# A change to a kernel

A Trainium2 kernel in raw Bass. Each change is traced through the code before it is run; then its result is given, and at the end why.

## The inputs

From the reference program:

~~~python
kernel_name = 'mk_hybrid_d1_jaxref_r8_17b80a'
~~~

The reference program's inputs, by name, type and shape:

~~~text
L0_attn_a_x: float32 [8, 256, 128]
L0_attn_a_norm_w: float32 [128]
L0_attn_a_norm_b: float32 [128]
L0_attn_a_W_in: float32 [512, 128]
L0_attn_a_conv_w: float32 [256, 4]
L0_attn_a_conv_b: float32 [256]
L0_attn_a_W_dt: float32 [256, 256]
L0_attn_a_b_dt: float32 [256]
L0_attn_a_W_B: float32 [16, 256]
L0_attn_a_W_C: float32 [16, 256]
L0_attn_a_D: float32 [256]
L0_attn_a_A_log: float32 [256, 16]
L0_attn_a_W_out: float32 [128, 256]
L0_attn_b_W_attn: float32 [128, 384]
L0_attn_b_b_attn: float32 [384]
L0_attn_b_W_proj: float32 [128, 128]
L0_attn_b_b_proj: float32 [128]
L0_ffn_Wr1: float32 [128, 32]
L0_ffn_br1: float32 [32]
L0_ffn_Wr2: float32 [32, 8]
L0_ffn_br2: float32 [8]
L0_ffn_Ws1: float32 [128, 512]
L0_ffn_bs1: float32 [512]
L0_ffn_Ws2: float32 [512, 128]
L0_ffn_bs2: float32 [128]
L0_ffn_We1: float32 [8, 128, 512]
L0_ffn_be1: float32 [8, 512]
L0_ffn_We2: float32 [8, 512, 128]
L0_ffn_be2: float32 [8, 128]
~~~

## The kernel

This version passes the check below. Parts that the changes do not touch are left out, as marked.

~~~python
from contextlib import ExitStack
import math
import concourse.bass as bass
from concourse import mybir
P = 128
F32 = mybir.dt.float32
BF16 = mybir.dt.bfloat16
U32 = mybir.dt.uint32
ALU = mybir.AluOpType
ACT = mybir.ActivationFunctionType
AX_X = mybir.AxisListType.X
def hybrid_block_kernel(nc, t, out):
    B, S, C = t["L0_attn_a_x"].shape
    T = B * S
    NT = T // P
    NCH, CT = 4, NT // 4
    CW = CT * P
    BPC = CW // S
    DI, NS = t["L0_attn_a_A_log"].shape
    KC = t["L0_attn_a_conv_w"].shape[1]
    NE, _, FI = t["L0_ffn_We1"].shape
    NI = FI // P
    RH = t["L0_ffn_Wr1"].shape[1]
    NH, HD = 16, C // 16
    NG, GH = 4, 4
# ... lines 26 to 28 left out
    with ExitStack() as ctx:
        def sb(name, shape, dt=F32):
            return ctx.enter_context(nc.sbuf_tensor(name, shape, dt))
        def sem(name):
            return ctx.enter_context(nc.semaphore(name))
        bank = [ctx.enter_context(nc.psum_tensor(f"bank{i}", [P, 512], F32)) for i in range(8)]
        X = sb("X", [P, NT, C])
        D = sb("D", [P, NT, C])
# ... lines 37 to 39 left out
        arena = sb("arena", [P, 4 * 2 * T])
# ... lines 41 to 71 left out
        BCs = sb("BCs", [P, T], BF16)
# ... lines 73 to 75 left out
        decay = sb("decay", [P, NR, BPC, S])
        xpad_f = xpad[:].rearrange("p s h b t -> p (s h b t)")
        inp = xpad_f[:, 0:NR * CW].rearrange("p (s t) -> p s t", s=NR)
        hst = conv[:].rearrange("p s h t -> p (s h) t")
        Csb = bcr
# ... lines 81 to 87 stand in the diff
        we = sb("we", [P, NE, EW])
        b1n = w_nat[0:NX * NI, 1536:1536 + P]
        b1s = sb("b1s", [P, NI])
        wr1 = sb("wr1", [P, RH])
        wr2 = sb("wr2", [RH, NE])
        br1 = sb("br1", [RH, 1])
        br2 = sb("br2", [P, NE])
        r1 = ybuf[0:RH, :, :]
# ... lines 96 to 104 stand in the diff
        gsum = sb("gsum", [P, NT])
        top8 = sb("top8", [P, NT, 8])
        idx8 = sb("idx8", [P, NT, 8], U32)
        idxf = sb("idxf", [P, NT, 2])
        wk = sb("wk", [P, 4, NT])
        pick = w_nat[:, 1216:1472].rearrange("p (q n e) -> p q n e", q=2, n=NT)
        both = w_nat[:, 256:384].rearrange("p (n e) -> p n e", n=NT)
        tot = w_nat[:, 512:640].rearrange("p (e n) -> p e n", e=NE)
        run = w_nat[:, 640:768].rearrange("p (e n) -> p e n", e=NE)
        more = w_nat[:, 768:896].rearrange("p (e n) -> p e n", e=NE)
        nblk = sb("nblk", [P, NE])
        endb = sb("endb", [P, NE])
# ... lines 117 to 142 stand in the diff
        rb = arena[:, 8320:8448].rearrange("p (h i) -> p h i", h=2 * NH)
        wqk = sb("wqk", [P, 2 * NH, 32])
        bat = arena[0:1, 9888:9888 + 2 * C]
        rope = arena[:, 10144:10400].rearrange("p (q h i) -> p q h i", q=2, h=2 * NH)
        bra = arena[0:1, 8448:8576].rearrange("p (h i) -> p h i", h=2 * NH)
        brb = arena[0:1, 8576:8704].rearrange("p (h i) -> p h i", h=2 * NH)
        sel_f = arena[:, 9728:9728 + 2 * NS]
        cmask_f = arena[:, 9760:9760 + P]
# ... lines 151 to 164 left out
        rden = sb("rden", [P, 2, QT, GH])
        yat = conv_f[:, 2 * S:4 * S].rearrange("p (s q h d) -> p s q h d", s=2, q=QT, h=NH)
        yT = conv_f[:, 4 * S:6 * S].rearrange("p (s t) -> p s t", s=2)
        ld_x = sem("ld_x")
        ld_a = sem("ld_a")
# ... lines 170 to 176 stand in the diff
        st_cp = sem("st_cp")
        st_const = sem("st_const")
        st_A = sem("st_A")
        st_rope = sem("st_rope")
        st_bq = sem("st_bq")
        st_bqc = sem("st_bqc")
        st_qz = sem("st_qz")
        out_done = sem("out_done")
        def chunk(c, n=CT):
            return bass.ds(c * n, n)
        def cols(c, n=CW):
            return bass.ds(c * n, n)
        def bcast(ap, n):
# ... lines 190 to 195 stand in the diff
        def ln_vector(v, k, src, dst):
            s = LN[k]
            nc.vector.tensor_reduce(st_sum[:], src, AX_X, ALU.add).then_inc(s["m"], 1)
            v.wait_ge(s["m"], 1)
            nc.vector.tensor_scalar(st_mean[:], st_sum[:], 1.0 / C, None, ALU.mult).then_inc(s["m"], 1)
            v.wait_ge(s["m"], 2)
            nc.vector.tensor_tensor(dst, src, bcast(st_mean[:], C), ALU.subtract).then_inc(s["c"], 1)
            v.wait_ge(s["q"], 1)
            nc.vector.tensor_reduce(st_sum[:], SQ[:].rearrange("p (n c) -> p n c", c=C), AX_X,
                                    ALU.add).then_inc(s["v"], 1)
# ... lines 206 to 208 left out
        def ln_scalar(a, k, src):
            s = LN[k]
            a.wait_ge(s["c"], 1)
            nc.scalar.activation(SQ[:], src[:].rearrange("p n c -> p (n c)"), ACT.Square).then_inc(s["q"], 1)
# ... lines 213 to 216 left out
        m1_st, m1_tr, m1_xn, m1_xz, m1_xe, m1_ze, m1_cd, m1_cv, m1_xc = (
            sem("m1_" + q) for q in ("st", "tr", "xn", "xz", "xe", "ze", "cd", "cv", "xc"))
        m2_mm, m2_ab, m2_ex, m2_re, m2_hi, m2_r, m2_md, m2_st, m2_ln = (
            sem("m2_" + q) for q in ("mm", "ab", "ex", "re", "hi", "r", "md", "st", "ln"))
        m2_dt, m2_dx, m2_pt, m2_px = (sem("m2_" + q) for q in ("dt", "dx", "pt", "px"))
# ... lines 222 to 231 stand in the diff
        def each_block(engine, step):
            with engine.Fori(0, NB // UB - 1) as i:
                for j in range(UB):
                    step(i, j)
            for j in range(UB):
                step(NB // UB - 1, j)
        def exists(i, j):
            return j < UB or not isinstance(i, int)
        XB, RB = (0, 1, 6, 7), (2, 3, 4, 2)
        def ffn_scalar(a, k, ln):
            f = FS
            ln_scalar(a, ln, D)
# ... lines 244 to 252 stand in the diff
            nc.scalar.activation(wk[:, 1, :], wk[:, 0, :], ACT.Exp, scale=1.0 / 2).then_inc(f["ga"], 1)
            with a.Fori(0, NCH // 2) as i:
                for s in range(2):
                    c = 2 * i + s
                    a.wait_ge(f["l2"], c + 1 + k * RUN["l2"])
                    for b in range(NI):
                        a.wait_ge(f["l1"], c * NI + b + 1 + k * RUN["l1"])
                        nc.scalar.activation(hsT[s][:, b, :], bank[b][:], ACT.Silu,
                                             bias=b1s[:, b:b + 1]).then_inc(f["h"], 1)
            def x_out(i, j):
                a.wait_ge(f["bt"], i * UB + j + 1 + UB + k * RUN["bt"])
                nc.scalar.activation(xbT[:, j % UB, :], bank[j % 2][:, 0:P], ACT.Copy).then_inc(f["bx"], 1)
            def hidden(i, j):
                a.wait_ge(f["wc"], i * UB + j + 1 + k * RUN["wc"])
                a.wait_ge(f["b1"], i * UB + j + 1 + k * RUN["b1"])
# ... lines 268 to 270 left out
                last.then_inc(f["bh"], 1)
            def step(i, j):
                if exists(i, j + 2):
                    x_out(i, j + 2)
                if exists(i, j + 1):
                    hidden(i, j + 1)
            x_out(0, 0)
            x_out(0, 1)
            hidden(0, 0)
# ... lines 280 to 321 stand in the diff
            for c in range(NCH):
                nc.vector.tensor_tensor(D[:, c * CT:(c + 1) * CT, :], D[:, c * CT:(c + 1) * CT, :],
                                        bcast(st_r[:, c * CT:(c + 1) * CT], C), ALU.mult).then_inc(f["st"], 1)
            for c in range(NCH):
                v.wait_ge(f["r1"], c + 1 + k * RUN["r1"])
                if c >= 2:
                    v.wait_ge(f["lg"], c - 1 + k * RUN["lg"])
                nc.vector.tensor_scalar(r1[:, c % 2, :], bank[RB[c]][0:RH, :], br1[:, 0:1], 0.0, ALU.add,
                                        ALU.max).then_inc(f["r1s"], 1)
            g = [k * RUN["g"]]
            def then(ins):
                ins.then_inc(f["g"], 1)
                g[0] += 1
                v.wait_ge(f["g"], g[0])
            logits = bank[5][:, 0:NT * NE].rearrange("p (n e) -> p n e", e=NE)
            v.wait_ge(f["lg"], NCH + k * RUN["lg"])
            then(nc.vector.tensor_tensor(gate[:], logits, br2[:].unsqueeze(1).broadcast_to([P, NT, NE]), ALU.add))
            then(nc.vector.tensor_reduce(gmx[:], gate[:], AX_X, ALU.max))
            nc.vector.tensor_tensor(gex[:], gate[:], bcast(gmx[:], NE), ALU.subtract).then_inc(f["ge"], 1)
            v.wait_ge(f["ga"], 1 + k * RUN["ga"])
# ... lines 342 to 351 left out
            nc.vector.tensor_tensor(wk[:, 0, :], top8[:, :, 1], top8[:, :, 0], ALU.subtract).then_inc(f["ge"], 1)
            v.wait_ge(f["g"], g[0])
            then(nc.vector.tensor_copy(idxf[:], idx8[:, :, 0:2]))
            for q in range(2):
                nc.vector.tensor_tensor(pick[:, q, :, :], iota[:, 0:NE].unsqueeze(1).broadcast_to([P, NT, NE]),
                                        bcast(idxf[:, :, q], NE), ALU.is_equal).then_inc(f["g"], 1)
            g[0] += 2
            v.wait_ge(f["g"], g[0])
            nc.vector.tensor_tensor(both[:], pick[:, 0, :, :], pick[:, 1, :, :], ALU.add).then_inc(f["mk"], 1)
            v.wait_ge(f["ga"], 2 + k * RUN["ga"])
# ... lines 362 to 364 left out
            v.wait_ge(f["pf"], 2 + k * RUN["pf"])
# ... lines 366 to 373 left out
            then(nc.vector.tensor_tensor(begb[:], endb[:], nblk[:], ALU.subtract))
            then(nc.vector.tensor_tensor(run[:], run[:], tot[:], ALU.subtract))
            then(nc.vector.scalar_tensor_tensor(out=more[:], in0=bcast(begb[:], NT), scalar=float(P), in1=run[:],
                                                op0=ALU.mult, op1=ALU.add))
            then(nc.vector.tensor_tensor(posn[:], bank[6][:, 0:NT * NE].rearrange("p (n e) -> p n e", e=NE),
                                         more[:].rearrange("p e n -> p n e"), ALU.add))
            for q in range(2):
                nc.vector.tensor_tensor(pick[:, q, :, :], pick[:, q, :, :], posn[:], ALU.mult).then_inc(f["g"], 1)
# ... lines 382 to 393 stand in the diff
                                        X[:, c * CT:(c + 1) * CT, :], ALU.add).then_inc(f["x"], 1)
            v.wait_ge(f["x"], NCH + 2 + k * RUN["x"])
            nc.vector.tensor_tensor(X[:], X[:], bs2[:].unsqueeze(1).broadcast_to([P, NT, C]), ALU.add)\
                .then_inc(f["x"], 1)
            flat = we[:].rearrange("p e w -> p (e w)")
            def weights(i, j, first=False):
                if not first:
                    v.wait_ge(f["b2"], i * UB + j - 1 + k * RUN["b2"])
                    v.wait_ge(f["by"], i * UB + j + 1 + k * RUN["by"])
# ... lines 403 to 433 stand in the diff
                            v.wait_ge(f["dn"], n + c * CT + 1 + k * RUN["dn"])
                        nc.vector.scalar_tensor_tensor(out=X[:, n, :], in0=yin[:, q, n, :], scalar=wk[:, 3 - q, n:n + 1],
                                                       in1=X[:, n, :], op0=ALU.mult, op1=ALU.add).then_inc(f["dn"], 1)
            v.wait_ge(f["dn"], 2 * NT + k * RUN["dn"])
            assert g[0] == (k + 1) * RUN["g"]
        def ffn_tensor(pe, k):
            f = FS
            for c in range(NCH):
                pe.wait_ge(f["st"], c + 1 + k * RUN["st"])
                for n in range(CT):
                    last = nc.tensor.transpose(bank[XB[c]][:, n * P:(n + 1) * P], D[:, c * CT + n, :], ident[:])
                last.then_inc(f["tr"], 1)
            def hidden_router(c):
                pe.wait_ge(f["xt"], c + 1 + k * RUN["xt"])
                if c == 3:
                    pe.wait_ge(f["r1s"], 1 + k * RUN["r1s"])
                nc.tensor.matmul(bank[RB[c]][0:RH, :], wr1[:], xT[:, c * CW:(c + 1) * CW], start=True, stop=True)\
                    .then_inc(f["r1"], 1)
            def logits(c):
                pe.wait_ge(f["r1s"], c + 1 + k * RUN["r1s"])
                for n in range(CT):
                    at = (c * CT + n) * NE
                    last = nc.tensor.matmul(bank[5][:, at:at + NE], r1[:, c % 2, n * P:(n + 1) * P], wr2[:],
                                            start=True, stop=True)
                last.then_inc(f["lg"], 1)
# ... lines 459 to 465 left out
            def shared1(c):
                for b in range(NI):
                    pe.wait_ge(f["h"], c * NI + b + 1 + k * RUN["h"])
                    nc.tensor.matmul(bank[b][:], w1[:, b * P:(b + 1) * P], xT[:, c * CW:(c + 1) * CW],
                                     start=True, stop=True).then_inc(f["l1"], 1)
            def shared2(c):
                pe.wait_ge(f["h"], c * NI + NI + NI + k * RUN["h"])
                pe.wait_ge(f["x"], c + 1 + k * RUN["x"])
                for n in range(CT):
                    for b in range(NI):
                        last = nc.tensor.matmul(bank[4 + c % 2][:, n * C:(n + 1) * C],
                                                hsT[c % 2][:, b, n * P:(n + 1) * P], w2[:, b, :],
                                                start=(b == 0), stop=(b == NI - 1))
                last.then_inc(f["l2"], 1)
            shared1(0)
            pe.wait_ge(f["mk"], 1 + k * RUN["mk"])
# ... lines 482 to 491 stand in the diff
                pe.wait_ge(f["bx"], i * UB + j + 1 + k * RUN["bx"])
                nc.tensor.transpose(bank[j % 2][:, 0:P], xrow[:, j % UB, 0:C], ident[:]).then_inc(f["bt"], 1)
            def layer1(i, j):
                n = i * UB + j
                pe.wait_ge(f["wc"], n + 1 + k * RUN["wc"])
                pe.wait_ge(f["bx"], n + 1 + 2 + k * RUN["bx"])
                pe.wait_ge(f["bh"], n + 1 + k * RUN["bh"])
                for b in range(NI):
                    last = nc.tensor.matmul(bank[2 + j % 2][:, b * P:(b + 1) * P], wst[j % UB][:, b * P:(b + 1) * P],
                                            xbT[:, j % UB, :], start=True, stop=True)
                last.then_inc(f["b1"], 1)
            def layer2(i, j):
                n = i * UB + j
                pe.wait_ge(f["bh"], n + 1 + 2 + k * RUN["bh"])
                pe.wait_ge(f["by"], n + 3 + k * RUN["by"])
                for b in range(NI):
                    at = FI + NI + b * C
                    last = nc.tensor.matmul(bank[4 + j % 2][:, 0:C], hbT[:, j % UB, b, :], wst[j % UB][:, at:at + C],
                                            start=(b == 0), stop=(b == NI - 1))
                last.then_inc(f["b2"], 1)
            def step(i, j):
                if exists(i, j + 2):
                    turn(i, j + 2)
                if exists(i, j + 1):
                    layer1(i, j + 1)
                layer2(i, j)
# ... lines 518 to 528 left out
        def owners(units, dve):
            n, outs = {"v": 0, "a": 0}, []
            for u in range(units):
                who = "v" if u in dve else "a"
# ... lines 533 to 535 left out
        S_OUT, S_N = owners(16, (SQ0,))
        T_OUT, T_N = owners(16, (0, 1, 4, 5, TV, 8, 9, 11, 12, TP))
        CREDIT = {"sa": S_N["a"] - 9, "ta": T_N["a"] - 1, "tv": T_N["v"] - 1}
        def s_out(b, u):
            who, n = S_OUT[u]
            return AS["s" + who], (b + 1) * S_N[who] + n
        def t_out(b, u):
            who, n = T_OUT[u]
# ... lines 544 to 548 left out
        def exps_done(b, g):
            step, u = s_unit(g, 2)
# ... lines 551 to 560 left out
        def probsT(g, kt):
            qw = S - kt * P
            at = 0 if kt == 0 else GH * S
# ... lines 564 to 566 left out
        def attention_scalar(a):
# ... lines 568 to 608 left out
            def step(b, s, more):
                exps(b, 1)
                pt_out(b, 0)
                if more:
                    x_out(b + 1, 1 - s)
                else:
                    a.wait_ge(*t_out(b, TX - 1))
                    a.sem_inc(f["ta"], 1)
                exps(b, 2)
                o_out(b, 0)
                pt_out(b, 1)
                exps(b, 3)
                o_out(b, 1)
                pt_out(b, 2)
                if more:
                    q_out(b + 1, 1 - s)
                o_out(b, 2)
                if more:
                    k_out(b + 1, 1 - s)
                pt_out(b, 3)
                o_out(b, 3)
                if more:
                    exps(b + 1, 0)
                a.wait_ge(f["yt"], b + 1)
                nc.scalar.activation(yT[:, s, :], bank[4 + TY % 2][:, 0:S], ACT.Copy).then_inc(f["ta"], 1)
# ... lines 634 to 638 left out
        def attention_vector(v):
# ... lines 640 to 644 left out
            def maxima(b, g):
                step, u = s_unit(g, 2)
                v.wait_ge(*exps_done(b if g >= 2 else b - 1, (g - 2) % NG))
                for r, (qt, j0, nj) in enumerate(HQ):
                    v.wait_ge(f["s"], b * 3 * NG + 3 * g + r + 1)
                    sc = bank[s_unit(g, r)[1] % 4][:].rearrange("p (j k) -> p j k", j=nj)
# ... lines 651 to 680 left out
            def step(b, s, more):
                pt_out(b, 0)
                maxima(b, 2)
                pt_out(b, 1)
                maxima(b, 3)
                norm(b, s, 0)
                if more:
                    v_out(b + 1, 1 - s)
                else:
                    v.wait_ge(*t_out(b, 5))
                    v.sem_inc(f["tv"], 1)
                pt_out(b, 2)
                if more:
                    q_out(b + 1, 1 - s)
                norm(b, s, 1)
                pt_out(b, 3)
                norm(b, s, 2)
                if more:
                    maxima(b + 1, 0)
                norm(b, s, 3)
                if more:
                    maxima(b + 1, 1)
                if more and not (isinstance(b, int) and b + 2 >= B):
                    rows_out(b + 2, s)
                v.wait_ge(f["p"], b + 1)
                if isinstance(b, int) or s == 0:
                    v.wait_ge(f["xb"], 1)
                xb = X[:, chunk(b, QT), :]
                nc.vector.tensor_tensor(xb, bank[4 + TP % 2][:, 0:S].rearrange("p (q c) -> p q c", q=QT), xb,
                                        ALU.add).then_inc(f["tv"], 1)
# ... lines 711 to 720 left out
        def attention_tensor(pe):
            f = AS
            def scores(b, s, g):
                for r, (qt, j0, nj) in enumerate(HQ):
                    step, u = s_unit(g, r)
# ... lines 726 to 736 left out
            def transposes(b, s, g):
                for r, (qt, kt) in enumerate(((0, 0), (1, 0), (1, 1))):
                    if r < 2:
                        step, u = s_unit(g, (0, 2)[r])
# ... lines 741 to 756 left out
            def o_transposes(b, s, g):
                pe.wait_ge(f["oe"], b * NG + g + 1 + 1)
                pe.wait_ge(f["y"], b * NG + g + 1)
                for qt in range(QT):
                    at = (g % 2) * S + qt * P
# ... lines 762 to 787 left out
            def step(b, s, more):
                transposes(b, s, 0)
                scores(b, s, 2)
                if more:
                    x_transposes(b + 1, 1 - s)
                pv(b, s, 0)
                transposes(b, s, 1)
                scores(b, s, 3)
                o_transposes(b, s, 0)
                pv(b, s, 1)
                if more:
                    values(b + 1, 1 - s)
                transposes(b, s, 2)
                if more:
                    project(b + 1, 1 - s, SQ0, f["q"], 0)
                o_transposes(b, s, 1)
                pv(b, s, 2)
                if more:
                    project(b + 1, 1 - s, SK0, f["k"], NH)
                transposes(b, s, 3)
                o_transposes(b, s, 2)
                pv(b, s, 3)
                if more:
                    scores(b + 1, 1 - s, 0)
                o_transposes(b, s, 3)
                if more:
                    scores(b + 1, 1 - s, 1)
                pe.wait_ge(f["y"], b * NG + NG + 1)
                pe.wait_ge(*t_free(b, TY))
                for q in range(QT):
                    last = nc.tensor.transpose(bank[4 + TY % 2][:, q * P:(q + 1) * P],
                                               yat[:, s, q, :, :].rearrange("p h d -> p (h d)"), ident[:])
                last.then_inc(f["yt"], 1)
                pe.wait_ge(*t_out(b, TY))
                for q in range(QT):
                    last = nc.tensor.matmul(bank[4 + TP % 2][:, q * P:(q + 1) * P], yT[:, s, q * P:(q + 1) * P],
                                            wpj[:], start=True, stop=True)
                last.then_inc(f["p"], 1)
# ... lines 826 to 834 left out
        def _(sp):
            xv = t["L0_attn_a_x"].rearrange("b (q p) c -> p (b q) c", p=P)
            for c in range(NCH):
                sp.dma_start(X[:, c * CT:(c + 1) * CT, :], xv[:, c * CT:(c + 1) * CT, :]).then_inc(ld_x, 16)
            def load(key, s, dst, src, **how):
                sp.dma_start(dst, src, **how).then_inc(s, 16)
                n_ld[key] += 16
# ... lines 842 to 857 left out
            sp.wait_ge(st_wbc, 1)
# ... lines 859 to 874 left out
            for e in range(NE):
                load("f", ld_f, we[:, e, FI + NI:EW - C].rearrange("p (i c) -> p i c", c=C),
                     t["L0_ffn_We2"][e].rearrange("(i p) c -> p i c", p=P))
                load("f", ld_f, we[:, e, EW - C:EW], t["L0_ffn_be2"][e].partition_broadcast(P))
            load("f", ld_f, wr1[:], t["L0_ffn_Wr1"])
            load("f", ld_f, wr2[:], t["L0_ffn_Wr2"])
            load("f", ld_f, br1[:], t["L0_ffn_br1"].rearrange("(p a) -> p a", a=1))
            load("f", ld_f, br2[:], t["L0_ffn_br2"].partition_broadcast(P))
# ... lines 883 to 890 stand in the diff
            for c in range(NCH):
                sp.wait_ge(FS["dn"], 2 * (c + 1) * CT + RUN["dn"])
                sp.dma_start(ov[:, c * CT:(c + 1) * CT, :], X[:, c * CT:(c + 1) * CT, :]).then_inc(out_done, 16)
            sp.wait_ge(out_done, 16 * NCH)
        LOADED_A, LOADED_F, LOADED_B = n_ld["a"], n_ld["f"], n_ld["b"]
# ... lines 896 to 908 stand in the diff
            nc.gpsimd.memset(xpad[:], 0.0).then_inc(st_zero, 1)
            nc.gpsimd.memset(decay[:, :, :, 0:1], 0.0).then_inc(st_zero, 1)
            pool.wait_ge(st_wbc, 1)
            nc.gpsimd.memset(wqk[:], 0.0).then_inc(st_zero, 1)
# ... lines 913 to 919 left out
            nc.gpsimd.tensor_copy(cmask[:].rearrange("p (j k) -> p j k", k=P),
                                  cmask_f.unsqueeze(1).broadcast_to([P, 512 // P, P])).then_inc(st_const, 1)
            pool.wait_ge(ld_b, LOADED_B)
            n = 0
            for w, wa, wb, o in ((wat[:, 0:2 * C], ra, rb, wqk[:, :, 0:HD]),
# ... lines 925 to 929 left out
                for first, second, op in ((0, 1, ALU.subtract), (1, 0, ALU.add)):
                    nc.gpsimd.tensor_tensor(wa, pair[:, :, :, first], cos, ALU.mult).then_inc(st_rope, 1)
                    nc.gpsimd.tensor_tensor(wb, pair[:, :, :, second], sin, ALU.mult).then_inc(st_rope, 1)
                    n += 2
                    pool.wait_ge(st_rope, n)
                    nc.gpsimd.tensor_tensor(turned[:, :, :, first], wa, wb, op).then_inc(st_rope, 1)
# ... lines 936 to 945 left out
            with pool.Fori(0, NCH) as c:
                for n in range(NS):
                    pool.wait_ge(m3_cs, c * NS + n + 1 + 2)
                    for h in range(2):
                        k = 2 * n + h
                        pool.wait_ge(m3_sc, c * 2 * NS + k + 1 + NR)
                        nc.gpsimd.tensor_tensor(hst[:, k % NR, :], hst[:, k % NR, :], Csb[:, n % 2, :],
                                                ALU.mult).then_inc(m3_hc, 1)
            pool.wait_ge(m3_x, 2 * NCH)
            nc.gpsimd.memset(arena[:, 0:8192], 0.0).then_inc(st_qz, 1)
# ... lines 956 to 961 left out
        def _(act):
# ... lines 963 to 969 left out
            act.sem_inc(FS["bx"], 2)
            act.sem_inc(FS["bh"], 2)
# ... lines 972 to 1001 left out
            with act.Fori(0, NCH // 2) as i:
                for s in range(2):
# ... lines 1004 to 1011 left out
                    nc.scalar.activation(BCs[:, cols(c)], bank[4 + s][:], ACT.Copy).then_inc(m2_hi, 1)
# ... lines 1013 to 1026 left out
            with act.Fori(0, NCH) as c:
                act.wait_ge(st_A, 2)
                for n in range(NS):
                    act.wait_ge(m3_cb, c * NS + n + 1)
                    act.wait_ge(m3_hc, c * 2 * NS + 2 * n + 2)
                    nc.scalar.activation(Csb[:, n % 2, :], bank[2 + n % 2][:], ACT.Copy).then_inc(m3_cs, 1)
# ... lines 1033 to 1043 left out
            ffn_scalar(act, 1, "lnf1")
        @block.vector
        def _(v):
            v.sem_inc(m1_cv, 4)
            v.sem_inc(m2_re, 4)
            v.sem_inc(m2_r, 2)
            v.sem_inc(m3_sc, NR)
            v.sem_inc(m3_b, 4)
            v.sem_inc(m3_ya, 2)
            v.sem_inc(FS["x"], 2)
            v.sem_inc(FS["by"], UB)
            v.sem_inc(FS["bd"], UB)
            v.sem_inc(AS["tv"], CREDIT["tv"])
            v.sem_inc(AS["y"], 1)
            v.wait_ge(ld_x, 16 * NCH)
            ln_vector(v, "ln0", X[:], U[:])
            nc.vector.tensor_tensor(U[:], U[:], bcast(st_r[:], C), ALU.mult).then_inc(LN["ln0"]["r"], 1)
            v.wait_ge(LN["ln0"]["r"], 2)
            ln_vector(v, "ln1", U[:], D[:])
            for n, dst in enumerate((winT[:].rearrange("p a b -> p (a b)"), wdtT[:].rearrange("p a b c -> p (a b c)"),
                                     wboT[:].rearrange("p a b -> p (a b)"))):
                v.wait_ge(st_tr, n + 1)
                nc.vector.tensor_copy(dst, bank[n][:, 0:dst.shape[1]]).then_inc(st_cp, 1)
            v.wait_ge(ld_a, LOADED_A)
            with v.Fori(0, NCH // 2) as i:
                for s in range(2):
                    c = 2 * i + s
                    v.wait_ge(m1_tr, c + 1)
                    nc.vector.tensor_tensor(stage[:, s, :, :], D[:, chunk(c), :], bcast(st_r[:, chunk(c)], C),
                                            ALU.mult).then_inc(m1_st, 1)
                for s in range(2):
                    c = 2 * i + s
                    for k in range(KC):
                        for h in range(2):
                            src = xpad[:, s, h, :, k:k + S]
                            dst = conv[:, s, h, :].rearrange("p (b t) -> p b t", b=BPC)
                            if k == 0:
                                v.wait_ge(m1_xe, 2 * c + h + 1 + 4)
                                v.wait_ge(m1_xc, 2 * c + h + 1)
                                nc.vector.tensor_scalar(dst, src, cw[:, h, 0:1], cb[:, h:h + 1], ALU.mult,
                                                        ALU.add).then_inc(m1_cd, 1)
# ... lines 1085 to 1090 left out
            nc.vector.tensor_copy(b1s[:], bank[7][:, 0:NI]).then_inc(st_cp, 1)
# ... lines 1092 to 1096 left out
            nc.vector.tensor_scalar(Am[:], Am[:], -1.0, None, ALU.mult).then_inc(st_A, 1)
# ... lines 1098 to 1129 left out
            def scan(c, k, last=False):
# ... lines 1131 to 1137 left out
                nc.vector.tensor_tensor_scan(hst[:, k % NR, :], decay[:, k % NR, :, :].rearrange("p b t -> p (b t)"),
                                             inp[:, k % NR, :], 0.0, ALU.mult, ALU.add).then_inc(m3_sc, 1)
            def gate_y(c):
                for h in range(2):
                    v.wait_ge(m3_ns, c * 2 * NS + 2 * NS - 1 + h + NR)
                    nc.vector.scalar_tensor_tensor(out=ybuf[:, h, :], in0=xc[:, h, cols(c)], scalar=Dv[:, h:h + 1],
                                                   in1=bank[4 + h][:], op0=ALU.mult, op1=ALU.add).then_inc(m3_ya, 1)
# ... lines 1145 to 1148 left out
            def residual(c):
                v.wait_ge(m3_o, c + 1)
                nc.vector.tensor_tensor(U[:, chunk(c), :], bank[6][:].rearrange("p (n c) -> p n c", c=C),
                                        U[:, chunk(c), :], ALU.add).then_inc(m3_x, 1)
# ... lines 1153 to 1165 left out
                        gate_y(c)
                    if k == TURN - 1:
                        residual(c)
            for k in range(TURN, 2 * NS):
                scan(NCH - 1, k, last=k == 2 * NS - 1)
# ... lines 1171 to 1176 stand in the diff
            ffn_vector(v, 1, "lnf1")
        @block.tensor
        def _(pe):
            pe.sem_inc(m1_tr, 2)
            pe.sem_inc(m3_ns, NR)
            pe.sem_inc(FS["l2"], 2)
            pe.sem_inc(FS["bt"], UB)
            pe.sem_inc(FS["b2"], 2)
            pe.sem_inc(AS["t"], 6)
            pe.sem_inc(AS["o"], 2)
            pe.sem_inc(AS["ot"], 2)
# ... lines 1188 to 1203 left out
            with pe.Fori(0, NCH // 2) as i:
# ... lines 1205 to 1210 left out
                for s in range(2):
                    c = 2 * i + s
                    pe.wait_ge(m1_xn, c + 1)
                    for e in range(4):
                        if e < 2:
                            dst = bank[2 * s + e]
                            pe.wait_ge(m1_xe, 2 * c + e + 1)
                        else:
                            dst = bank[4 + e - 2]
                            pe.wait_ge(m1_ze, 2 * c + e - 2 + 1)
                        nc.tensor.matmul(dst[:], winT[:, e, :], xnT[:, s, :], start=True, stop=True).then_inc(m1_xz, 1)
            pe.wait_ge(m1_xn, NCH)
            pe.wait_ge(ld_f, LOADED_F)
            nc.tensor.transpose(bank[7][:, 0:NX * NI], b1n, ident[0:NX * NI, 0:NX * NI]).then_inc(st_tr, 1)
# ... lines 1225 to 1277 left out
            with pe.Fori(0, NCH - 1) as c:
                for n in range(1, NS):
                    sum_state(c, n)
                sum_state(c + 1, 0)
                project_y(c)
# ... lines 1283 to 1288 stand in the diff
            ffn_tensor(pe, 1)
_OUTS = [((8, 256, 128), "float32")]
def _constants():
    import numpy as np
    P, NS, NE, NH, HD = 128, 16, 8, 16, 8
    k = np.arange(P)
    sel = ((k[:, None] % 32 == np.arange(2 * NS)[None, :]) & (k[:, None] < 96)).astype(np.float32)
    mask = np.where(k[None, :] > k[:, None], -1e30, 0.0).astype(np.float32)
    theta = 1.0 / 10000.0 ** (np.arange(0, HD, 2, dtype=np.float32) / HD)
    ang = np.arange(NH, dtype=np.float32)[:, None] * theta[None, :].astype(np.float32)
    scale = np.concatenate([np.full((NH, 1), 1.0 / np.sqrt(HD)), np.ones((NH, 1))])
    rope = np.stack([np.tile(f(ang), (2, 1)) * scale for f in (np.cos, np.sin)]).astype(np.float32)
    return {
        "c_ident": np.eye(P, dtype=np.float32), "c_sel": sel, "c_mask": mask,
# ... lines 1303 to 1309 stand in the diff
    import numpy as _np
    import concourse.bacc as _bacc
    from concourse import mybir as _mybir
    from concourse.bass_utils import run_bass_kernel_spmd as _run
# ... lines 1314 to 1319 left out
    shape, dtype = _OUTS[0]
# ... lines 1321 to 1324 left out
~~~

## The check

Each version is built for the chip and then run in the instruction-level simulator with its race detector on. The run must end, and the outputs must be finite and agree with the reference within bounds. A version can fail by a data race, a semaphore race, a deadlock, NaN or inf, wrong values, a read of memory that it has not written, or a refusal by the build. The simulator fills memory that was never written with NaN and refuses most reads of bytes that still belong to an earlier tile.

## Change 1, to the kernel above

~~~diff
--- before.py
+++ after.py
@@ -81,7 +81,6 @@
         ybuf = xnT
         NB, UB = -(-((2 * T + NE * (P - 1)) // P) // 4) * 4, 4
         EW = FI + NI + NI * C + C
-        SW = C + 1
         w1 = sb("w1", [P, FI])
         w2 = sb("w2", [P, NI, C])
         bs2 = sb("bs2", [P, C])
@@ -96,9 +95,11 @@
         tri = sb("tri", [P, P])
         ones = sb("ones", [P, P])
         iota = sb("iota", [P, NB])
+        starts = sb("starts", [P, NB + 1])
+        lanes = sb("lanes", [P, P])
         iotaP = sb("iotaP", [P, NT])
         fresh = sb("fresh", [P, NE, NT])
-        dest = sb("dest", [P, 2, NT])
+        dest = sb("dest", [P, 2 * NT])
         gate = w_nat[:, 0:128].rearrange("p (n e) -> p n e", n=NT)
         gex = w_nat[:, 128:256].rearrange("p (n e) -> p n e", n=NT)
         gmx = sb("gmx", [P, NT])
@@ -117,26 +118,32 @@
         begb = sb("begb", [P, NE])
         posn = w_nat[:, 384:512].rearrange("p (n e) -> p n e", n=NT)
         slotf = sb("slotf", [P, 2, NT])
-        slot = sb("slot", [P, 2, NT], U32)
+        blk = sb("blk", [P, 2 * NT])
+        lane = sb("lane", [P, 2 * NT])
         past = w_nat[:, 896:1216].rearrange("p (b e) -> p b e", b=NB)
         ebf = sb("ebf", [P, NB])
         eb = sb("eb", [P, NB], mybir.dt.int32)
-        hole = sb("hole", [P, SW])
-        pay = arena[:, 8192:8192 + 2 * NT * SW].rearrange("p (q n w) -> p q n w", q=2, n=NT)
+        who = sb("who", [P, 3, NB])
         yin = arena[:, 8192:8192 + 2 * NT * C].rearrange("p (q n c) -> p q n c", q=2, n=NT)
-        at = 8192 + 2 * NT * SW
-        wst = [arena[:, a:a + EW] for a in (at, at + EW, 8192, 8192 + EW)]
-        at += 2 * EW
-        xrow = arena[:, at:at + UB * SW].rearrange("p (s w) -> p s w", s=UB)
-        at += UB * SW
+        lane1 = arena[:, 8192:8192 + 2 * NT * P].rearrange("p (n j) -> p n j", j=P)
+        at = 8192 + 2 * NT * P
+        reach = arena[:, at:at + 2 * NT * (NB + 1)].rearrange("p (n b) -> p n b", b=NB + 1)
+        at += 2 * NT * (NB + 1)
+        blk1 = arena[:, at:at + 2 * NT * NB].rearrange("p (n b) -> p n b", b=NB)
+        at += 2 * NT * NB
+        wst = [arena[:, 8192 + u * EW:8192 + (u + 1) * EW] for u in range(UB)]
+        assert 8192 + UB * EW <= at
+        xrow = arena[:, at:at + UB * C].rearrange("p (s w) -> p s w", s=UB)
+        at += UB * C
         xbT = arena[:, at:at + UB * P].rearrange("p (s w) -> p s w", s=UB)
         assert at + UB * P <= 16384
         hbT = conv[:].rearrange("p s h t -> p (s h t)").rearrange("p (s i t) -> p s i t", s=UB, i=NI)
         hsT = [decay[:].rearrange("p r b t -> p (r b t)").rearrange("p (i t) -> p i t", i=NI),
                xpad_f[:, 0:NI * CW].rearrange("p (i t) -> p i t", i=NI)]
         yrow = bcr[:].rearrange("p s t -> p (s t)")[:, 0:UB * C].rearrange("p (s c) -> p s c", s=UB)
+        trow = sb("trow", [P, UB], U32)
         drow = sb("drow", [P, UB], U32)
-        slots = [nc.dram_tensor(f"slots{k}", [NB * P, SW], F32).ap() for k in range(2)]
+        rows_x = [nc.dram_tensor(f"rows_x{k}", [T, C], F32).ap() for k in range(2)]
         results = nc.dram_tensor("results", [2 * T, C], F32).ap()
         wat = sb("wat", [P, 3 * C])
         ra = arena[:, 8192:8320].rearrange("p (h i) -> p h i", h=2 * NH)
@@ -170,7 +177,6 @@
         ld_f = sem("ld_f")
         ld_b = sem("ld_b")
         n_ld = {"x": 0, "a": 0, "f": 0, "b": 0}
-        st_hole = sem("st_hole")
         st_zero = sem("st_zero")
         st_wbc = sem("st_wbc")
         st_tr = sem("st_tr")
@@ -190,6 +196,7 @@
             return ap.unsqueeze(ap.ndim).broadcast_to(list(ap.shape) + [n])
         act_steps = sem("act_steps")
         pool_steps = sem("pool_steps")
+        dve_steps = sem("dve_steps")
         def apart(engine, steps=act_steps):
             engine.sem_inc(steps, 1)
         LN = {k: {q: sem(f"{k}_{q}") for q in ("m", "c", "q", "v", "s", "r")} for k in ("ln0", "ln1", "lnf0", "lnb", "lnf1")}
@@ -222,10 +229,10 @@
         m3_a, m3_bb, m3_cb, m3_cs, m3_b, m3_sc, m3_hc, m3_ns, m3_ya, m3_y, m3_o, m3_x = (
             sem("m3_" + q) for q in ("a", "bb", "cb", "cs", "b", "sc", "hc", "ns", "ya", "y", "o", "x"))
         FS = {q: sem(f"f_{q}") for q in (
-            "st", "tr", "xt", "r1", "r1s", "lg", "g", "ge", "ga", "mk", "pf", "ix", "eb", "py", "pd", "sc",
-            "l1", "h", "l2", "x", "ld0", "ld1", "ld2", "ld3", "bt", "bx", "wc", "b1", "bh", "b2", "by", "bd", "so0", "so1", "so2", "so3", "dn")}
-        RUN = dict(st=NCH, tr=NCH, xt=NCH, r1=NCH, r1s=NCH, lg=NCH, g=2 * NT + 26, ge=2, ga=2, mk=1, pf=2, ix=1, eb=1,
-                   py=2, pd=2, sc=16 * 2 * NT, l1=NCH * NI, h=NCH * NI, l2=NCH, x=NCH + 1, ld=16 * (NB // UB + 2), bt=NB, bx=NB, wc=NB,
+            "st", "tr", "xt", "r1", "r1s", "lg", "g", "ge", "ga", "mk", "pf", "nx", "bk", "lo", "ic", "wh", "eb", "xw", "ft",
+            "l1", "h", "l2", "x", "ld0", "ld1", "ld2", "ld3", "bt", "bx", "wc", "b1", "bh", "b2", "by", "bd", "so0", "so1", "so2", "so3", "yl0", "yl1", "yl2", "yl3", "dn")}
+        RUN = dict(st=NCH, tr=NCH, xt=NCH, r1=NCH, r1s=NCH, lg=NCH, g=2 * NT + 32, ge=2, ga=2, mk=1, pf=2, nx=2 * NT + 1, bk=2, lo=4, ic=1, wh=1, eb=1,
+                   xw=16 * NCH, ft=NB, l1=NCH * NI, h=NCH * NI, l2=NCH, x=NCH + 1, ld=16 * NB // UB, yl=32, bt=NB, bx=NB, wc=NB,
                    b1=NB, bh=NB, b2=NB, by=NB, bd=NB, so=16 * NB // UB, dn=2 * NT)
         AS = {q: sem(f"a_{q}") for q in ("st", "tr", "q", "k", "v", "s", "m", "sa", "sv", "t", "ta", "tv", "o", "oe",
                                          "ot", "rd", "y", "yt", "p", "xb")}
@@ -244,9 +251,6 @@
             for c in range(NCH):
                 a.wait_ge(f["tr"], c + 1 + k * RUN["tr"])
                 nc.scalar.activation(xT[:, cols(c)], bank[XB[c]][:], ACT.Copy).then_inc(f["xt"], 1)
-            a.wait_ge(f["st"], NCH + k * RUN["st"])
-            for q in range(2):
-                nc.scalar.activation(pay[:, q, :, 0:C], D[:], ACT.Copy).then_inc(f["py"], 1)
             a.wait_ge(f["ge"], 1 + k * RUN["ge"])
             nc.scalar.activation(gex[:], gex[:], ACT.Exp).then_inc(f["ga"], 1)
             a.wait_ge(f["ge"], 2 + k * RUN["ge"])
@@ -280,42 +284,40 @@
             each_block(a, step)
         def ffn_pool(p, k):
             f = FS
-            p.wait_ge(LN["lnf0" if k == 0 else "lnf1"]["r"], 1)
-            for q in range(2):
-                nc.gpsimd.tensor_copy(pay[:, q, :, C], dest[:, q, :]).then_inc(f["pd"], 1)
-            for u in range(UB):
-                p.wait_ge(f[f"so{u}"], 16 + k * RUN["so"])
-            p.wait_ge(f["py"], 2 + k * RUN["py"])
-            p.wait_ge(f["pd"], 2 + k * RUN["pd"])
-            p.wait_ge(f["ix"], 1 + k * RUN["ix"])
-            for n in range(NT):
-                for q in range(2):
-                    nc.gpsimd.indirect_dma_start(slots[k], bass.IndirectOffsetOnAxis(ap=slot[:, q, n:n + 1], axis=0),
-                                                 pay[:, q, n, :], None).then_inc(f["sc"], 16)
-            with p.Fori(0, NB // UB) as i:
-                for u in range(UB):
-                    n = i * UB + u
-                    p.wait_ge(f["by"], n + 1 + UB + k * RUN["by"])
-                    apart(p, pool_steps)
-                    nc.gpsimd.indirect_dma_start(results, bass.IndirectOffsetOnAxis(ap=drow[:, u:u + 1], axis=0),
-                                                 yrow[:, u, :], None, bounds_check=2 * T - 1,
-                                                 oob_is_err=False).then_inc(f[f"so{u}"], 16)
+            def gather(i, j, first=False):
+                it = i + j // UB
+                if not first:
+                    p.wait_ge(f["bt"], i * UB + j + 1 + k * RUN["bt"])
+                p.wait_ge(f["ft"], i * UB + j + 1 + k * RUN["ft"])
+                apart(p, pool_steps)
+                nc.gpsimd.indirect_dma_start(xrow[:, j % UB, :], None, rows_x[k],
+                                             bass.IndirectOffsetOnAxis(ap=trow[:, j % UB:j % UB + 1], axis=0))\
+                    .then_inc(f[f"ld{j % UB}"], 16)
+            def step(i, j):
+                if exists(i, j + UB):
+                    gather(i, j + UB)
+                p.wait_ge(f["by"], i * UB + j + 1 + UB + k * RUN["by"])
+                apart(p, pool_steps)
+                nc.gpsimd.indirect_dma_start(results, bass.IndirectOffsetOnAxis(ap=drow[:, j:j + 1], axis=0),
+                                             yrow[:, j, :], None, bounds_check=2 * T - 1,
+                                             oob_is_err=False).then_inc(f[f"so{j}"], 16)
+            p.wait_ge(f["xw"], (k + 1) * RUN["xw"])
+            for j in range(UB):
+                gather(0, j, first=True)
+            each_block(p, step)
         def ffn_sync(sp, k):
             f = FS
-            sp.wait_ge(f["sc"], 16 * 2 * NT + k * RUN["sc"])
-            with sp.Fori(0, NB // UB) as i:
-                for u in range(UB):
-                    n = i * UB + u
-                    sp.wait_ge(f["bt"], n + 1 + k * RUN["bt"])
-                    sp.wait_ge(f["bd"], n + 1 + k * RUN["bd"])
-                    sp.dma_start(xrow[:, u, :], slots[k][bass.ds(n * P, P), :]).then_inc(f[f"ld{u}"], 16)
+            xv = rows_x[k].rearrange("(n p) c -> p n c", p=P)
+            for c in range(NCH):
+                sp.wait_ge(f["st"], c + 1 + k * RUN["st"])
+                sp.dma_start(xv[:, c * CT:(c + 1) * CT, :], D[:, c * CT:(c + 1) * CT, :]).then_inc(f["xw"], 16)
             for u in range(UB):
                 sp.wait_ge(f[f"so{u}"], 16 * (NB // UB) + 16 + k * RUN["so"])
             yv = results.rearrange("(q n p) c -> p q n c", q=2, p=P)
             for c in range(NCH):
                 for q in range(2):
                     sp.dma_start(yin[:, q, c * CT:(c + 1) * CT, :],
-                                 yv[:, q, c * CT:(c + 1) * CT, :]).then_inc(f[f"ld{c}"], 16)
+                                 yv[:, q, c * CT:(c + 1) * CT, :]).then_inc(f[f"yl{c}"], 16)
         def ffn_vector(v, k, ln):
             f = FS
             ln_vector(v, ln, X[:], D[:])
@@ -382,12 +384,32 @@
             g[0] += 2
             v.wait_ge(f["g"], g[0])
             then(nc.vector.tensor_reduce(slotf[:], pick[:], AX_X, ALU.add))
-            nc.vector.tensor_copy(slot[:], slotf[:]).then_inc(f["ix"], 1)
+            at = slotf[:].rearrange("p q n -> p (q n)")
+            then(nc.vector.tensor_tensor(reach, bcast(at, NB + 1), starts[:].unsqueeze(1).broadcast_to([P, 2 * NT, NB + 1]),
+                                         ALU.is_ge))
+            nc.vector.tensor_reduce(blk[:], reach, AX_X, ALU.add).then_inc(f["bk"], 1)
+            nc.vector.tensor_tensor(blk1, reach[:, :, 0:NB], reach[:, :, 1:NB + 1], ALU.subtract).then_inc(f["nx"], 1)
+            v.wait_ge(f["bk"], 1 + k * RUN["bk"])
+            nc.vector.scalar_tensor_tensor(out=lane[:], in0=blk[:], scalar=-float(P), in1=at, op0=ALU.mult,
+                                           op1=ALU.add).then_inc(f["bk"], 1)
+            v.wait_ge(f["nx"], 1 + k * RUN["nx"])
+            nc.vector.tensor_tensor(blk1, blk1, bcast(dest[:], NB), ALU.mult).then_inc(f["nx"], 1)
+            v.wait_ge(f["bk"], 2 + k * RUN["bk"])
+            for n in range(2 * NT):
+                last = nc.vector.tensor_scalar(lane1[:, n, :], lanes[:], lane[:, n:n + 1], None, ALU.is_equal)
+                last.then_inc(*((f["lo"], 1) if n % 8 == 7 else (f["nx"], 1)))
             then(nc.vector.tensor_tensor(past[:], endb[:].unsqueeze(1).broadcast_to([P, NB, NE]), bcast(iota[:], NE),
                                          ALU.is_le))
             then(nc.vector.tensor_reduce(ebf[:], past[:], AX_X, ALU.add))
             then(nc.vector.tensor_scalar(ebf[:], ebf[:], NE - 1.0, float(EW), ALU.min, ALU.mult))
             nc.vector.tensor_copy(eb[:], ebf[:]).then_inc(f["eb"], 1)
+            v.wait_ge(f["ic"], 1 + k * RUN["ic"])
+            then(nc.vector.tensor_scalar(who[:, 2, :], bank[7][:, 0:NB], 0.0, float(4 * T), ALU.is_equal, ALU.mult))
+            then(nc.vector.tensor_tensor(who[:, 2, :], bank[7][:, 0:NB], who[:, 2, :], ALU.add))
+            then(nc.vector.tensor_scalar(who[:, 0, :], who[:, 2, :], 1.0, None, ALU.subtract))
+            then(nc.vector.tensor_scalar(who[:, 1, :], who[:, 0, :], float(T), -float(T), ALU.is_ge, ALU.mult))
+            then(nc.vector.tensor_tensor(who[:, 1, :], who[:, 1, :], who[:, 0, :], ALU.add))
+            nc.vector.tensor_scalar(who[:, 1, :], who[:, 1, :], float(T - 1), None, ALU.min).then_inc(f["wh"], 1)
             for c in range(NCH):
                 v.wait_ge(f["l2"], c + 1 + 2 + k * RUN["l2"])
                 nc.vector.tensor_tensor(X[:, c * CT:(c + 1) * CT, :], bank[4 + c % 2][:].rearrange("p (n c) -> p n c", c=C),
@@ -403,31 +425,41 @@
                 col = v.value_load(eb[0:1, bass.ds(i * UB + j, 1)] if not isinstance(i, int) else
                                    eb[0:1, i * UB + j:i * UB + j + 1], min_val=0, max_val=(NE - 1) * EW)
                 nc.vector.tensor_copy(wst[j % UB], flat[:, bass.ds(col, EW)]).then_inc(f["wc"], 1)
+            def fetch(i, j, first=False):
+                if not first:
+                    v.wait_ge(f[f"ld{j % UB}"], 16 * (i + j // UB) + k * RUN["ld"])
+                n = i * UB + j
+                src = who[:, 1, n:n + 1] if isinstance(n, int) else who[:, 1, bass.ds(n, 1)]
+                nc.vector.tensor_copy(trow[:, j % UB:j % UB + 1], src).then_inc(f["ft"], 1)
             def where(i, j):
-                it = i + j // UB
-                v.wait_ge(f[f"so{j % UB}"], 16 * (it + 1) + k * RUN["so"])
-                v.wait_ge(f[f"ld{j % UB}"], 16 * (it + 1) + k * RUN["ld"])
-                nc.vector.tensor_copy(drow[:, j % UB:j % UB + 1], xrow[:, j % UB, C:SW]).then_inc(f["bd"], 1)
+                v.wait_ge(f[f"so{j % UB}"], 16 * (i + j // UB + 1) + k * RUN["so"])
+                apart(v, dve_steps)
+                n = i * UB + j
+                src = who[:, 0, n:n + 1] if isinstance(n, int) else who[:, 0, bass.ds(n, 1)]
+                nc.vector.tensor_copy(drow[:, j % UB:j % UB + 1], src).then_inc(f["bd"], 1)
             def result(i, j):
                 v.wait_ge(f["b2"], i * UB + j + 1 + 2 + k * RUN["b2"])
                 nc.vector.tensor_tensor(yrow[:, j % UB, :], bank[4 + j % 2][:, 0:C], wst[j % UB][:, EW - C:EW],
                                         ALU.add).then_inc(f["by"], 1)
             def step(i, j):
+                if exists(i, j + UB):
+                    fetch(i, j + UB)
                 if exists(i, j + 1):
                     where(i, j + 1)
                 result(i, j)
                 if exists(i, j + UB - 1):
                     weights(i, j + UB - 1)
+            v.wait_ge(f["wh"], 1 + k * RUN["wh"])
+            for j in range(UB):
+                fetch(0, j, first=True)
             v.wait_ge(f["eb"], 1 + k * RUN["eb"])
             for j in range(UB - 1):
-                if j == 2:
-                    v.wait_ge(f["sc"], 16 * 2 * NT + k * RUN["sc"])
                 weights(0, j, first=True)
             where(0, 0)
             each_block(v, step)
             v.wait_ge(f["x"], NCH + 2 + 1 + k * RUN["x"])
             for c in range(NCH):
-                v.wait_ge(f[f"ld{c}"], (k + 1) * RUN["ld"])
+                v.wait_ge(f[f"yl{c}"], (k + 1) * RUN["yl"])
                 for q in range(2):
                     for n in range(c * CT, (c + 1) * CT):
                         if q:
@@ -482,10 +514,21 @@
             flat = both[:].rearrange("p n e -> p (n e)")
             nc.tensor.matmul(bank[6][:, 0:NT * NE], tri[:], flat, start=True, stop=True).then_inc(f["pf"], 1)
             nc.tensor.matmul(bank[7][:, 0:NT * NE], ones[:], flat, start=True, stop=True).then_inc(f["pf"], 1)
-            for c in range(1, NCH):
-                shared1(c)
-                shared2(c - 1)
-            shared2(NCH - 1)
+            shared1(1)
+            shared2(0)
+            shared1(2)
+            shared2(1)
+            for n in range(2 * NT):
+                if n == 0:
+                    pe.wait_ge(f["nx"], 2 + k * RUN["nx"])
+                if n % 8 == 0:
+                    pe.wait_ge(f["lo"], n // 8 + 1 + k * RUN["lo"])
+                last = nc.tensor.matmul(bank[7][:, 0:NB], lane1[:, n, :], blk1[:, n, :], start=(n == 0),
+                                        stop=(n == 2 * NT - 1))
+            last.then_inc(f["ic"], 1)
+            shared1(3)
+            shared2(2)
+            shared2(3)
             pe.wait_ge(f["h"], NCH * NI + NI + k * RUN["h"])
             def turn(i, j):
                 pe.wait_ge(f[f"ld{j % UB}"], 16 * (i + j // UB + 1) + k * RUN["ld"])
@@ -883,8 +926,6 @@
             load("f", ld_f, iota[:], t["c_iota"].partition_broadcast(P))
             load("f", ld_f, iotaP[:], t["c_iotaP"].partition_broadcast(P))
             load("f", ld_f, fresh[:], t["c_fresh"].partition_broadcast(P))
-            load("f", ld_f, dest[:], t["c_dest"])
-            load("f", ld_f, tri[:], t["c_tri"])
             ffn_sync(sp, 0)
             ffn_sync(sp, 1)
             ov = out.rearrange("b (q p) c -> p (b q) c", p=P)
@@ -896,13 +937,9 @@
         @block.gpsimd
         def _(pool):
             pool.sem_inc(m3_hc, 4)
-            nc.gpsimd.memset(hole[:, 0:C], 0.0).then_inc(st_hole, 1)
-            nc.gpsimd.memset(hole[:, C:SW], float(4 * T)).then_inc(st_hole, 1)
-            pool.wait_ge(st_hole, 2)
-            half = NB // 2
-            for u in range(UB):
-                nc.gpsimd.dma_start(slots[u // 2].rearrange("(n p) w -> p n w", p=P)[:, u % 2 * half:(u % 2 + 1) * half, :],
-                                    hole[:].unsqueeze(1).broadcast_to([P, half, SW])).then_inc(FS[f"so{u}"], 16)
+            for u, (dst, name) in enumerate(((tri, "c_tri"), (dest, "c_dest"), (starts, "c_starts"), (lanes, "c_lanes"))):
+                src = t[name] if len(t[name].shape) > 1 else t[name].partition_broadcast(P)
+                nc.gpsimd.dma_start(dst[:], src).then_inc(FS[f"so{u}"], 16)
             nc.gpsimd.memset(wbc_n, 0.0).then_inc(st_wbc, 1)
             nc.gpsimd.memset(eps_t[:], EPS).then_inc(st_zero, 1)
             nc.gpsimd.memset(one_t[:], 1.0).then_inc(st_zero, 1)
@@ -1171,6 +1208,8 @@
             gate_y(NCH - 1)
             residual(NCH - 1)
             v.wait_ge(m3_x, 2 * NCH)
+            for u in range(UB):
+                v.wait_ge(FS[f"so{u}"], 16)
             ffn_vector(v, 0, "lnf0")
             v.wait_ge(st_qz, 3)
             attention_vector(v)
@@ -1283,6 +1322,7 @@
             for n in range(1, NS):
                 sum_state(NCH - 1, n, last=n >= NS - 2)
             project_y(NCH - 1)
+            pe.wait_ge(FS["so0"], 16)
             ffn_tensor(pe, 0)
             pe.wait_ge(st_qz, 3)
             attention_tensor(pe)
@@ -1303,7 +1343,9 @@
         "c_rope": rope, "c_iota": np.arange(40, dtype=np.float32),
         "c_iotaP": P * np.arange(16, dtype=np.float32),
         "c_fresh": np.tile((np.arange(16) > 0).astype(np.float32), (NE, 1)),
-        "c_dest": (k[:, None, None] + P * np.arange(32).reshape(2, 16)[None]).astype(np.float32),
+        "c_dest": (1 + k[:, None] + P * np.arange(32)[None]).astype(np.float32),
+        "c_starts": P * np.arange(41, dtype=np.float32),
+        "c_lanes": np.arange(-P, 0, dtype=np.float32),
         "c_tri": (k[:, None] < k[None, :]).astype(np.float32),
     }
 def kernel(**inputs):
~~~

### Trace

1. Hunks in order.
- `SW`, `hole`, `pay`, `slot`, `slots`, `st_hole` go; new SBUF tensors `starts`, `lanes`, `blk`, `lane`, `who`, `trow`; `dest` becomes [P, 32].
- Arena views: `lane1`, `reach`, `blk1`, and moved `wst`, `xrow`, `xbT`; DRAM `rows_x`.
- Semaphores: new `nx, bk, lo, ic, wh, xw, ft, yl*`, `dve_steps`; `g` grows by 6, `ld` becomes 160.
- Scalar loses its `st` wait and the `pay` copies.
- Pool gathers `xrow` through `trow` and scatters through `drow`; sync stores `D` to `rows_x`.
- Vector builds the inverse index; `fetch` is new, `where` changes.
- Tensor adds 32 matmuls into `bank[7]`.
- Four constants load from Pool on `so0..so3`; `c_dest` is now 1-based.

2. Sizes. T=2048, NT=16, NB=40 (`c_iota`), UB=4. `yin` and `lane1` are arena 8192..12288, `reach` 12288..13600, `blk1` 13600..14880, `xrow` 14880..15392, `xbT` 15392..15904, below 16384. With NI=4 (banks 0 to 3 in `shared1`), EW=1156 and `wst` spans 8192..12816; the assert holds. So `wst` overlaps `lane1`, `yin` and the start of `reach`. New SBUF is under 2 KiB per partition.

3. Constants. Each `so{u}` gets 16 from its constant load, as from the removed hole DMAs, so the `16*(it+1)` offsets stand. Vector waits for all four before `ffn_vector(v, 0)`; tensor waits `so0` for `tri`. `LOADED_F` is counted by `load`, so it follows.

4. Counts. `g`: one `then` for `reach` plus five for `who` gives +6. `nx`: two `blk1` increments plus 28 of the `lane1` writes gives 30 per run, but `RUN["nx"]` is 2·16+1 = 33. `lo` is 4, `bk` 2, `ft` 4+36 = 40, each `ld` 10·16 = 160, `yl` 32, `xw` 64; these agree. The `nx` figure does not.

5. Resolving `nx`. Could `last.then_inc(*((f["lo"], 1) if n % 8 == 7 else (f["nx"], 1)))` give more than 28? For n in 0..31, n = 7, 15, 23, 31 go to `lo`; the other 28 go to `nx`. Run 0 waits for `nx` ≥ 1 on vector and ≥ 2 on tensor, both met. After run 0 `nx` is 30. In run 1 the subtract into `blk1` raises it to 31, then `v.wait_ge(f["nx"], 1 + k * RUN["nx"])` needs 34. Every printed increment of `nx` is on the vector engine, and those still to come stand behind this wait. The printed vector credits name `x`, `by`, `bd`, not `nx`; the name is new, so code that the diff leaves untouched cannot increment it by name. Vector stops in run 1 at 31 against 34. Tensor stops at its wait for 35, Pool at `ft` ≥ 41, sync at `so`, and `out_done` is never reached.

6. The question is now whether run 0, attention or the start of run 1 meets a race first. The gather: `xrow` is written by Pool after `xw` ≥ 64 (all four stores to `rows_x[0]`) and `ft`. Block n=4 needs `bt` ≥ 5: credit 4 plus the transpose of block 0, the reader of slot 0. Block 39 needs 40, that is 36 transposes, the last being block 35, slot 3. `turn` waits `ld` ≥ 16·(it+1). Closed.

7. `trow`. `fetch` of block 4 waits `ld0` ≥ 16, the gather of block 0 that read it; block 39 waits `ld3` ≥ 144, the gather of block 35. One gather per `ld` semaphore is in flight. Is there a cycle? In step (0,0) vector needs the gather of block 0 only, which depends on `ft` ≥ 1 and `xw`. No cycle.

8. `drow`. `where` of block n waits `so` ≥ 16·(it+1), the previous scatter from that slot. The scatter of block n waits only `by`, raised by `result(n)`, with no wait on `bd`. Is the `drow` write ordered? `result(n)` waits `b2` of block n; that chain runs through the scalar `hidden` and `wc`. Before the change the scatter carried the same single wait, and `bd` was waited on only by sync for slot reuse, four blocks later, which did not order the scatter either. `where(n)` and `result(n)` are separated on the vector queue by `result(n-1)` and `weights`. For block 0, `where(0,0)` is followed by `fetch` and `where(0,1)` before `result`. A small doubt remains over how the detector treats it.

9. `wst` over `lane1` and `reach`. Vector waits `ic`, raised by the last matmul that reads `lane1`, before `who` and `weights`; the Trainium skill, TensorE: Matmul & The Clock Gate, states that matmuls complete in program order. `lane1` writes are covered by `ic` through `lo` 1..4, each raised by the last of eight queue-ordered writes. `reach` readers are covered by `bk` ≥ 1 and `nx` ≥ 1. The removed `sc` wait guarded `pay`, which is gone.

10. `bank[7]`. The `ones` matmul result is read by vector after `pf` ≥ 2, into `tot` in left-out lines, ahead of the `then` chain that leads to `slotf` and `nx` ≥ 2. The new group uses `start=(n == 0)`, with no other matmul into the bank between. Vector reads it after `ic`. While it does, tensor writes banks 0 to 5 only. Order of waits: `shared2(1)` needs `x` ≥ 2, met by credit; `shared2(2)` needs `x` ≥ 3, raised after `who`, which needs only `ic`. `shared1(3)` needs `h` from scalar, which waits `l2` ≥ 3 for c=2, met by credit 2 plus `shared2(0)`. No cycle.

11. Values. `blk` is block+1, `lane` is position−128·(block+1) in −128..−1, matching `c_lanes`. Empty slots give 0, become 8192−1 in `who[:,0]`, above `bounds_check`; `who[:,1]` is clamped to 2047, in range of a fully written `rows_x`.

12. Removed waits. The scalar `st` wait guarded `pay`. Is the sync read of `D` finished before later writes to `D`? Pool waits `xw`, and vector waits `ld` in `fetch`, ahead of attention. Writes of `lane1`, `reach`, `blk1` over attention setup data (8192..10400) come after vector's `m3_x` wait and the routing chain; the last readers of that setup are partly left out. `xrow` now lies at 14880, and the earlier arena users finish before `m3_x` ≥ 8.

13. Weighing. The `nx` shortfall of step 5 holds on every schedule: 31 reached, 34 awaited, with the only producer being the waiter. The doubts of steps 8 and 12 are possible only and rest on detector behaviour or unprinted lines. The forecast is that run 0 and attention complete and the second feed-forward run hangs at the vector wait on `nx`.

Verdict before the run: it deadlocks (chance of passing: 3 in 100).

### Result

The version deadlocked.

~~~text
DeadlockException: Deadlock detected!
simulate(): machine quiescent with 18 timeline(s) still parked — deadlock:
  core 0 I-141: parked on SemWait { wait: SyncWait { sync_type: semaphore, id: 217, ant_name: Some("f_so0"), wait_mode: sem_ge_imm, wait_value: Some(336), wait_reg: None }, receive_overhead_ns: 0 }
  core 0 I-1901: parked on SemWait { wait: SyncWait { sync_type: semaphore, id: 201, ant_name: Some("f_l1"), wait_mode: sem_ge_reg, wait_value: None, wait_reg: Some("Activation_tmp_1898") }, receive_overhead_ns: 8 }
  core 0 I-4148: parked on SemWait { wait: SyncWait { sync_type: semaphore, id: 193, ant_name: Some("f_nx"), wait_mode: sem_ge_imm, wait_value: Some(34), wait_reg: None }, receive_overhead_ns: 7 }
[cut]
~~~

## Trying a fix

Step 5 already names this fault: the wait on `f_nx` for 34 is the vector wait `1 + k * RUN["nx"]` of run 1, which finds 31. `f_so0` at 336 and `f_l1` are followers; the message is cut. `RUN["nx"]` must equal the 30 increments.

~~~diff
--- before.py
+++ after.py
@@ -232,5 +232,5 @@
             "st", "tr", "xt", "r1", "r1s", "lg", "g", "ge", "ga", "mk", "pf", "nx", "bk", "lo", "ic", "wh", "eb", "xw", "ft",
             "l1", "h", "l2", "x", "ld0", "ld1", "ld2", "ld3", "bt", "bx", "wc", "b1", "bh", "b2", "by", "bd", "so0", "so1", "so2", "so3", "yl0", "yl1", "yl2", "yl3", "dn")}
-        RUN = dict(st=NCH, tr=NCH, xt=NCH, r1=NCH, r1s=NCH, lg=NCH, g=2 * NT + 32, ge=2, ga=2, mk=1, pf=2, nx=2 * NT + 1, bk=2, lo=4, ic=1, wh=1, eb=1,
+        RUN = dict(st=NCH, tr=NCH, xt=NCH, r1=NCH, r1s=NCH, lg=NCH, g=2 * NT + 32, ge=2, ga=2, mk=1, pf=2, nx=2 * NT - 2, bk=2, lo=4, ic=1, wh=1, eb=1,
                    xw=16 * NCH, ft=NB, l1=NCH * NI, h=NCH * NI, l2=NCH, x=NCH + 1, ld=16 * NB // UB, yl=32, bt=NB, bx=NB, wc=NB,
                    b1=NB, bh=NB, b2=NB, by=NB, bd=NB, so=16 * NB // UB, dn=2 * NT)
~~~

With 30 per run, run 1 waits for 31 on vector, raised by the subtract, and for 32 on tensor, raised by the multiply. The other new counts, `lo`, `bk`, `ft`, `ld`, `yl` and `xw`, agree with their increments. No space is added. The remaining risk is a race or a wrong value in run 1 that the hang hid, such as arena reuse after attention, which rests partly on left-out lines; it weighs little. Chance of passing: 88 in 100.

The patched version passed the check.

The run confirms that 30 per run removes the deadlock, and that run 1 brings no race or wrong value in the simulator; the patched version was not run on a chip. The patch cures the fault and gives up nothing: it only moves the thresholds of run 1. Raising `nx` three more times at the end of each run would also serve. Still left is `bd`, which is raised though no printed line waits on it.

## Why change 1 failed

The rule comes from the code: `k * RUN[...]` stands for all that run 0 adds to a semaphore, credits aside, so an entry used in a wait must equal the increments of one run. In such a wait run 0 multiplies the entry by zero and cannot show an error in it. Before the change there was no `nx`; the entry `ix=1`, which the change removes, matched the one increment on the copy into `slot`.

A chip would hang too (not run): the Trainium skill, Debugging Trainium Hangs, lists unsatisfiable semaphore waits as a cause.

The trace in hindsight. Steps 4 and 5 decided it. Step 7 is false in "vector needs the gather of block 0 only": `result` waits for `b2` ≥ 3, and `layer2` of block 0 stands behind `turn` of block 2, which waits for `ld2` ≥ 16; no cycle results. Step 12 is false in listing `reach` and `blk1` among the writes over 8192..10400: they start at 12288 and 13600, so only `lane1` overlaps that range. Step 10 (`tot`, the `h` credit) and step 12 (earlier arena users) rested on left-out lines. The doubts of steps 8 and 12 are settled for the simulator only: the patched version passed with the scatter's single wait on `by` and the same arena views.

To carry over. When a change adds a semaphore whose waits carry a per-run offset such as `k * RUN[...]`, or changes the increments of one, count its increments over one run, leaving out those that a condition routes to another semaphore, and check that the offset equals that count: a larger one can hang the second run, and a smaller one lets its waits pass early.
